# A change to a kernel

A Trainium2 kernel in Tile for eight cores. Each change is traced through the code before it is run; then its result is given, and at the end why.

## The inputs

From the reference program:

~~~python
kernel_name = 'mk_seq_postln_d1_jaxref_r4_a0f94d'
_drawn_inputs = setup_float32
def setup_float32(seed: int=0):
    np.random.seed(seed)
    _w = jnp.asarray
    def _L0_attn_setup():
        import math
        import jax, jax.numpy as jnp
        import numpy as np
        D = 256
        NH = 16
        DH = D // NH
        def _rope(q, k, base=10000.0):
            half = q.shape[-1] // 2
            freqs = jnp.arange(half, dtype=q.dtype) / half
            theta = 1.0 / base ** freqs
            t = jnp.arange(q.shape[-2], dtype=q.dtype)
            ang = t[:, None] * theta[None, :]
            cos = jnp.cos(ang)[None, None, :, :]
            sin = jnp.sin(ang)[None, None, :, :]
            def rot(x):
                x1, x2 = (x[..., :half], x[..., half:])
                return jnp.concatenate([x1 * cos - x2 * sin, x1 * sin + x2 * cos], axis=-1)
            return (rot(q), rot(k))
        key = jax.random.key(0)
        k1, k2, k3 = jax.random.split(key, 3)
        x = jax.random.normal(k1, (2, 512, D), dtype=jnp.float32)
        s = 1.0 / math.sqrt(D)
        W_qkv = jax.random.normal(k2, (D, 3 * D), dtype=jnp.float32) * s
        W_o = jax.random.normal(k3, (D, D), dtype=jnp.float32) * s
        return {'x': x, 'W_qkv': W_qkv, 'W_o': W_o}
    _L0_attn_in = _L0_attn_setup()
    def _L0_ffn_setup():
        import jax, jax.numpy as jnp
        import numpy as np
        IN_DIM = 256
        OUT_DIM = 256
        NUM_EXPERTS = 8
        TOP_K = 2
        key = jax.random.key(0)
        ks = jax.random.split(key, 5)
        s = 1.0 / np.sqrt(IN_DIM)
        x = jax.random.normal(ks[0], (4, 512, IN_DIM), dtype=jnp.float32)
        Wg = jax.random.uniform(ks[1], (IN_DIM, NUM_EXPERTS), jnp.float32, -s, s)
        bg = jnp.zeros((NUM_EXPERTS,), jnp.float32)
        We = jax.random.uniform(ks[2], (NUM_EXPERTS, OUT_DIM, IN_DIM), jnp.float32, -s, s)
        be = jax.random.uniform(ks[3], (NUM_EXPERTS, OUT_DIM), jnp.float32, -s, s)
        return {'x': x, 'Wg': Wg, 'bg': bg, 'We': We, 'be': be}
    _L0_ffn_in = _L0_ffn_setup()
    _d = {'L0_attn_x': _L0_attn_in['x'], 'L0_attn_W_qkv': _L0_attn_in['W_qkv'], 'L0_attn_W_o': _L0_attn_in['W_o'], 'L0_ffn_Wg': _L0_ffn_in['Wg'], 'L0_ffn_bg': _L0_ffn_in['bg'], 'L0_ffn_We': _L0_ffn_in['We'], 'L0_ffn_be': _L0_ffn_in['be']}
    _x0 = _d['L0_attn_x']
    _d['L0_attn_x'] = jax.random.normal(jax.random.fold_in(jax.random.key(0), 1), (16, 1024, 256), dtype=_x0.dtype)
    del _x0
    return _d
def setup_float32(seed=0):
    import zlib
    import numpy as np
    out = dict(_drawn_inputs(seed))
    spreads = {'L0_ffn_bg': (0.0, 0.1)}
    factors = {}
    for name, (base, spread) in spreads.items():
        noise = np.random.default_rng([zlib.crc32(name.encode()), seed]).standard_normal(out[name].shape)
        drawn = base * np.exp(spread * noise) if base else spread * noise
        out[name] = jnp.asarray(drawn.astype(out[name].dtype))
    for name, factor in factors.items():
        out[name] = (out[name] * factor).astype(out[name].dtype)
    return out
def setup_inputs():
    return {k: jnp.asarray(v).astype(jnp.bfloat16) for k, v in setup_float32(0).items()}
~~~

## The kernel

This version passes the check below.

~~~python
import numpy as np
import ml_dtypes
import concourse.bass as bass
import concourse.tile as tile
from concourse import mybir
from concourse.mybir import ActivationFunctionType as AF
from concourse.mybir import AluOpType as ALU
BF = mybir.dt.bfloat16
F32 = mybir.dt.float32
NB, T, D, NH, NE = 2, 1024, 256, 16, 8
LO, HI = 1e-30, 1e20
NT = T // 128
ET = mybir.EngineType
ORDERED = {ET.PE, ET.DVE, ET.Activation, ET.Pool, ET.SP}
def input_shard_spec():
    return {"L0_attn_x": (("core_a", "core_b", "hbm"), None, None)}
def _const_table():
    p = np.arange(128)
    d = p % 16
    theta = 1.0 / (10000.0 ** ((d // 2) / 8.0))
    ang = np.arange(T)[None, :] * theta[:, None]
    cos = np.cos(ang)
    sin = np.where(d % 2 == 0, -1.0, 1.0)[:, None] * np.sin(ang)
    ident = np.eye(128)
    small = ident
    even = ((p // 16) % 2 == 0).astype(np.float64)
    msk = np.stack([even, 1.0 - even], axis=1)
    return (
        np.concatenate([small, msk], axis=1).astype(ml_dtypes.bfloat16),
        np.concatenate([cos, sin], axis=1).astype(ml_dtypes.bfloat16),
    )
def kernel(tc, ins, outs):
    nc = tc.nc
    x_in, wqkv_in, wo_in = ins["L0_attn_x"], ins["L0_attn_W_qkv"], ins["L0_attn_W_o"]
    wg_in, bg_in, we_in, be_in = ins["L0_ffn_Wg"], ins["L0_ffn_bg"], ins["L0_ffn_We"], ins["L0_ffn_be"]
    out = outs[0]
    small_np, cs_np = _const_table()
    small_d = nc.inline_tensor(small_np, name="small_consts")
    cs_d = nc.inline_tensor(cs_np, name="rope_consts")
    PSUM = bass.MemoryType.PSUM
    with (
        tc.tile_pool(name="const", bufs=1) as cp,
        tc.tile_pool(name="work", bufs=5) as wp,
        tc.tile_pool(name="probs", bufs=23) as pp,
        tc.tile_pool(name="dram", bufs=1, space=bass.MemoryType.DRAM) as dp,
        tc.tile_pool(name="ps_s", bufs=3, space=PSUM) as ps_s,
        tc.tile_pool(name="ps_m", bufs=2, space=PSUM) as ps_m,
    ):
        wqk = pp.tile([128, 2, 512], BF, tag="p", name="wqk")
        wvv = cp.tile([128, 2, 256], BF, name="wvv")
        wsw = pp.tile([128, 2, 512], BF, tag="p", name="wsw")
        wpm = cp.tile([128, 2, 512], BF, name="wpm")
        sm = cp.tile([128, 128 + 2], BF, name="sm")
        cs = cp.tile([128, 2, T], BF, name="cs")
        wox = cp.tile([128, 2, 264], BF, name="wox")
        wo = wox[:, :, 0:256]
        wg = cp.tile([128, 2, NE], BF, name="wg")
        be = cp.tile([NE, D], BF, name="be")
        bgr = cp.tile([1, NE], BF, name="bgr")
        weT = cp.tile([128, 2, NE, D], BF, name="weT")
        xv = [x_in[b].rearrange("(t p) d -> p t d", p=128) for b in range(NB)]
        xs = [cp.tile([128, NT, 264], BF, name=f"x{b}") for b in range(NB)]
        for b in range(NB):
            nc.gpsimd.memset(xs[b][:, :, 256:264], 0.0)
        we_nat = [pp.tile([128, 2, 2, D], BF, tag="p", name="we") for _ in range(4)]
        nc.sync.dma_start(out=xs[0][:, 0:2, 0:256], in_=xv[0][:, 0:2, :])
        nc.scalar.dma_start(out=wqk[:], in_=wqkv_in[:, 0:512].rearrange("(k p) o -> p k o", p=128))
        nc.scalar.dma_start(out=wvv[:], in_=wqkv_in[:, 512:768].rearrange("(k p) o -> p k o", p=128))
        nc.sync.dma_start(out=sm[:], in_=small_d[:, :])
        csv = cs_d[:, :].rearrange("p (c t) -> p c t", c=2)
        nc.scalar.dma_start(out=cs[:, :, 0:256], in_=csv[:, :, 0:256])
        nc.scalar.dma_start(out=cs[:, :, 256:T], in_=csv[:, :, 256:T])
        for c in range(1, 4):
            nc.sync.dma_start(out=xs[0][:, 2 * c : 2 * c + 2, 0:256], in_=xv[0][:, 2 * c : 2 * c + 2, :])
        nc.sync.dma_start(out=wo, in_=wo_in[:, :].rearrange("(k p) o -> p k o", p=128))
        nc.sync.dma_start(out=wg[:], in_=wg_in[:, :].rearrange("(k p) e -> p k e", p=128))
        nc.sync.dma_start(out=be[:], in_=be_in[:, :])
        nc.sync.dma_start(out=bgr[:], in_=bg_in[:].unsqueeze(0))
        wev = we_in[:, :, :].rearrange("e (c p) i -> p e c i", p=128)
        for i in range(4):
            nc.sync.dma_start(out=we_nat[i][:], in_=wev[:, 2 * i : 2 * i + 2, :, :])
        for c in range(4):
            nc.sync.dma_start(out=xs[1][:, 2 * c : 2 * c + 2, 0:256], in_=xv[1][:, 2 * c : 2 * c + 2, :])
        ident = sm[:, 0:128]
        mskb = sm[:, 128:130]
        msk = cp.tile([128, 2], F32, name="msk")
        neg1 = cp.tile([128, 128], BF, name="neg1")
        warm = cp.tile([128, 1], F32, name="warm")
        mhalf = cp.tile([128, 1], F32, name="mhalf")
        gs = cp.tile([128, 2, NE], F32, name="gs")
        nc.gpsimd.memset(neg1[:], -1.0)
        nc.gpsimd.memset(mhalf[:], -0.5)
        nc.vector.memset(warm[:], 0.0)
        nc.scalar.activation(warm[:], warm[:], AF.Exp)
        xT = [cp.tile([128, 2, T], BF, name=f"xT{b}") for b in range(NB)]
        qT = [cp.tile([128, 2, T], BF, name=f"qT{b}") for b in range(NB)]
        kM = [[cp.tile([128, 2, T], BF, name=f"k{m}{b}") for m in range(2)] for b in range(NB)]
        va = [cp.tile([128, NT, NH, 17], BF, name=f"va{b}") for b in range(NB)]
        for b in range(NB):
            nc.gpsimd.memset(va[b][:, :, :, 16:17], 1.0)
        rdx = cp.tile([128, NB * NT * NH + 2], F32, name="rden")
        rden = rdx[:, 0 : NB * NT * NH].rearrange("p (t h) -> p t h", h=NH)
        obufs = {}
        every = dp.tile([8, NB * NT, 128, D], BF, name="every")
        wv = wqk[:].rearrange("p k (h s d) -> p k h s d", s=2, d=8)
        pv = wpm[:].rearrange("p k (h d s) -> p k h d s", s=2, d=8)
        sv = wsw[:].rearrange("p k (h d s) -> p k h d s", s=2, d=8)
        for k in range(2):
            for i in range(2):
                nc.vector.tensor_copy(pv[:, k, :, :, i], wv[:, k, :, i, :])
                (nc.gpsimd if i else nc.vector).tensor_copy(sv[:, k, :, :, i], wv[:, k, :, 1 - i, :])
        nc.vector.tensor_copy(msk[:], mskb)
        LAT, DLAT, SAFE = 220.0, 130.0, 450.0
        clk = dict(pe=0.0, dve=0.0, pool=0.0, act=0.0)
        bank = [0.0, 0.0]
        INF = float("inf")
        ents = []
        running = []
        nest = [0]
        class Ent:
            def __init__(self, gen, prio, long=False):
                self.gen, self.prio, self.alive = gen, prio, True
                self.nxt = next(gen)
                ents.append(self)
        final = []
        def resume(e):
            running.append(e)
            try:
                e.nxt = next(e.gen)
            except StopIteration:
                e.alive = False
                ents.remove(e)
            running.remove(e)
        def fill_dve(until):
            if nest[0]:
                return
            nest[0] += 1
            while True:
                best = None
                for e in ents:
                    if e.nxt[0] == "dve" and e not in running:
                        st = max(clk["dve"], e.nxt[1])
                        if best is None or (st, e.prio()) < best[:2]:
                            best = (st, e.prio(), e)
                if tail[0] and best is not None:
                    for e in ents:
                        if e in final and e.nxt[0] == "dve" and e not in running and e.nxt[1] < best[0] + best[2].nxt[2]:
                            best = (max(clk["dve"], e.nxt[1]), 0, e)
                if best is None or best[0] + best[2].nxt[2] > until + 60:
                    break
                resume(best[2])
            nest[0] -= 1
        def dve(cost, after):
            fill_dve(after)
            clk["dve"] = max(clk["dve"], after) + cost
            return clk["dve"]
        def pool(cost, after):
            clk["pool"] = max(clk["pool"], after) + cost
            return clk["pool"]
        TICK, HOT, WANT = 3413.0, 3060.0, 1.15
        ticks = {-1: 0.0}
        lag = [0.0]
        def idle_to(t):
            if t > clk["pe"]:
                lag[0] += (t - clk["pe"]) * WANT
                clk["pe"] = t
        def pe(cost, cols=None):
            cols = 1.9 * cost if cols is None else cols
            n = int(clk["pe"] // TICK)
            took = cost if ticks.get(n - 1, 0.0) >= HOT else 1.6 * cost
            clk["pe"] += took
            n = int(clk["pe"] // TICK)
            ticks[n] = ticks.get(n, 0.0) + cols
            lag[0] = max(lag[0] + took * WANT - cols, -600.0)
            return clk["pe"]
        def mtile(shape, dtype, name):
            i = min(range(len(bank)), key=lambda n: bank[n])
            assert bank[i] < INF
            bank[i] = INF
            if i < 2:
                return ps_m.tile(shape, dtype, tag="m", name=name), i
            return ps_s.tile(shape, dtype, tag="s", name=name), i
        spare = [None, 0.0]
        def warm_mm(out, n):
            nc.tensor.matmul(out, lhsT=neg1[:], rhs=cs[:, 0, 0:n], start=True, stop=True, skip_group_check=True)
            lag[0] = min(lag[0], 2000.0)
            return pe(n / 1.93, n)
        def keep_warm(limit):
            if tail[0] or lag[0] < limit:
                return
            if spare[0] is not None and spare[1] <= clk["pe"]:
                warm_mm(spare[0][:, 0, :, :], 512)
            elif min(bank) <= clk["pe"]:
                w, i = mtile([128, 512], F32, "warmup")
                bank[i] = warm_mm(w[:], 512)
        def free(i, t):
            bank[i] = t + 300.0
        longs = [0]
        tail = [False]
        def qkv(b, c):
            early = b == 0 and c == 0
            double = b == 0 and c < 2
            eng = nc.vector if double else nc.gpsimd
            sl = slice(c * 256, (c + 1) * 256)
            seq = list(due)
            prior = seq[: max(0, seq.index((b, c)) - 1)] if (b, c) in seq else []
            yield "pe", 0.0, 270.0, True, False, lambda: not any(key in chunk and chunk[key].alive for key in prior)
            tp, bk = mtile([128, 2, 256], BF, "tp")
            for i in range(2):
                for k in range(2):
                    nc.tensor.transpose(tp[:, k, i * 128 : (i + 1) * 128], xs[b][:, 2 * c + i, k * 128 : (k + 1) * 128], ident)
            t = pe(270)
            if early:
                nc.scalar.copy(xT[b][:, :, sl], tp[:])
                t += 700
            else:
                nc.vector.tensor_copy(xT[b][:, :, sl], tp[:])
                t = dve(330, t + LAT)
            free(bk, t)
            tx = t + LAT
            kr = wp.tile([128, 2, 256], BF, tag="kr", name="kr", bufs=2)
            raws = []
            tk = [0.0, 0.0]
            for s in range(2):
                for h in range(2 if double else 1):
                    yield "pe", tx, 270.0, True
                    ps, bk = mtile([128, 2, 256], F32, "ab")
                    for v in range(2):
                        w, g = ((wpm, wsw)[v], h) if double else (wpm, v)
                        col = s * 256 + g * 128
                        if v:
                            yield "pe", 0.0, 270.0, False
                        for k in range(2):
                            nc.tensor.matmul(ps[:, v, :], lhsT=w[:, k, col : col + 128], rhs=xT[b][:, k, sl], start=k == 0, stop=k == 1)
                        t = pe(265)
                    if double:
                        tt = wp.tile([128, 2, 256], BF, tag="rt", name="rt", bufs=2)
                        t = dve(600, t + LAT)
                        nc.vector.tensor_tensor(out=tt[:], in0=ps[:], in1=cs[:, :, sl], op=ALU.mult)
                        free(bk, t)
                        dst = kr[:, h, :] if s else qT[b][:, h, sl]
                        eng.tensor_tensor(out=dst, in0=tt[:, 0, :], in1=tt[:, 1, :], op=ALU.add)
                        tk[s] = dve(200, t + DLAT)
                    else:
                        raw = wp.tile([128, 2, 256], BF, tag="raw", name="raw", bufs=4)
                        t = dve(600, t + LAT)
                        nc.vector.tensor_copy(raw[:], ps[:])
                        free(bk, t)
                        swp = wp.tile([128, 2, 256], BF, tag="swp", name="swp", bufs=4)
                        for i in range(2):
                            nc.sync.dma_start(out=swp[i::2], in_=raw[1 - i :: 2])
                        raws.append((raw, swp, t + 3500))
            yield "pe", tx, 270.0, True
            ps, bk = mtile([128, 2, 256], F32, "vp")
            for i in range(2):
                tt = 2 * c + i
                if i:
                    yield "pe", 0.0, 270.0, False
                for k in range(2):
                    nc.tensor.matmul(ps[:, i, :], lhsT=xT[b][:, k, tt * 128 : (tt + 1) * 128], rhs=wvv[:, k, :], start=k == 0, stop=k == 1)
                t = pe(265)
            if early:
                t += 900
            else:
                t = dve(600, t + LAT)
            (nc.scalar.copy if early else nc.vector.tensor_copy)(va[b][:, 2 * c : 2 * c + 2, :, 0:16], ps[:].rearrange("p i (h d) -> p i h d", d=16))
            free(bk, t)
            for s, (raw, swp, ts) in enumerate(raws):
                tt = wp.tile([128, 2, 2, 256], BF, tag="rt2", name="rt2", bufs=2)
                for v, src in ((0, raw), (1, swp)):
                    yield "dve", ts if v else 0.0, 335.0
                    t = dve(335, ts if v else 0.0)
                    nc.vector.tensor_tensor(out=tt[:, v], in0=src[:], in1=cs[:, v : v + 1, sl].to_broadcast([128, 2, 256]), op=ALU.mult)
                eng.tensor_tensor(out=kr[:] if s else qT[b][:, :, sl], in0=tt[:, 0], in1=tt[:, 1], op=ALU.add)
                tk[s] = pool(1105, t + LAT)
            for m in range(2):
                yield "dve", tk[1] + LAT, 265.0
                dve(265, tk[1] + LAT)
                nc.vector.tensor_scalar(out=kM[b][m][:, :, sl], in0=kr[:], scalar1=msk[:, m : m + 1], scalar2=None, op0=ALU.mult)
        def prep():
            for e in range(NE):
                yield "pe", 0.0, 270.0, True
                tp, bk = mtile([128, 2, 256], BF, "wt")
                for oc in range(2):
                    for k in range(2):
                        nc.tensor.transpose(tp[:, k, oc * 128 : (oc + 1) * 128], we_nat[e // 2][:, e % 2, oc, k * 128 : (k + 1) * 128], ident)
                t = dve(331, pe(270) + LAT)
                nc.vector.tensor_copy(weT[:, :, e, :], tp[:])
                free(bk, t)
        def prep_gate():
            woT = pp.tile([128, 2, 256], BF, tag="p", name="woT")
            yield "pe", 0.0, 270.0, True
            tp, bk = mtile([128, 2, 256], BF, "wt")
            for oc in range(2):
                for k in range(2):
                    nc.tensor.transpose(tp[:, oc, k * 128 : (k + 1) * 128], wo[:, k, oc * 128 : (oc + 1) * 128], ident)
            t = dve(331, pe(270) + LAT)
            nc.vector.tensor_copy(woT[:], tp[:])
            free(bk, t)
            yield "pe", t + SAFE, 200.0, True
            ps, bk = mtile([128, 4, NE], F32, "gp")
            for k in range(2):
                for oc in range(2):
                    nc.tensor.matmul(ps[:, k, :], lhsT=woT[:, oc, k * 128 : (k + 1) * 128], rhs=wg[:, oc, :], start=oc == 0, stop=oc == 1)
            for k in range(2):
                nc.tensor.matmul(ps[:, 2, :], lhsT=neg1[:], rhs=wg[:, k, :], start=k == 0, stop=k == 1)
            nc.tensor.matmul(ps[:, 3, :], lhsT=neg1[0:1, :], rhs=bgr[0:1, :], start=True, stop=True)
            t = dve(160, pe(200) + LAT)
            nc.vector.tensor_copy(wox[:, :, 256:264], ps[:, 0:2])
            nc.vector.tensor_copy(gs[:], ps[:, 2:4])
            free(bk, t)
        def pv_work(b, t, P, tr):
            n = max(1, 14 // (t + 1))
            order = [0, 1, 2, 3, 8, 9, 10, 11, 4, 5, 6, 7, 12, 13, 14, 15]
            cost = 17.0 * (t + 1)
            yield "pe", tr[0], cost * n, True, True
            pvb, bk = mtile([128, 512], F32, "pv")
            pv = pvb[:, 0 : NH * 17].rearrange("p (h d) -> p h d", d=17)
            longs[0] += 1
            for hi, h in enumerate(order):
                if hi and (hi % n == 0 or hi == 8):
                    if lag[0] > 300 and not tail[0]:
                        warm_mm(pvb[:, 272:512], 240)
                    yield "pe", tr[hi // 8], cost * n, False
                g, j, par = h // 8, (h % 8) // 2, h % 2
                for kb in range(t + 1):
                    nc.tensor.matmul(pv[:, h, :], lhsT=P[kb][j // 2][:, j % 2, g * 2 + par, :], rhs=va[b][:, kb, h, :], start=kb == 0, stop=kb == t)
                pe(cost, cost)
                if hi % 8 == 7:
                    held[0] -= t + 1
            pv_end(b, t, pv, bk)
            longs[0] -= 1
        def pv_end(b, t, pv, bk):
            bt = b * NT + t
            td = dve(165, clk["pe"] + LAT)
            nc.vector.reciprocal(rden[:, bt, :], pv[:, :, 16])
            ybf = wp.tile([128, NH, 16], BF, name="ybf")
            td = dve(335, td + DLAT)
            nc.vector.tensor_tensor(out=ybf[:], in0=pv[:, :, 0:16], in1=rden[:, bt, :].unsqueeze(2).to_broadcast([128, NH, 16]), op=ALU.mult)
            free(bk, td)
            normed[0] += 1
            if normed[0] == NB * NT - 1:
                Ent(guard_most(td), lambda: 9)
            if normed[0] == NB * NT:
                Ent(guard(td), lambda: 9)
            post_q.append((bt, post_work(b, t, ybf, td + SAFE)))
            admit()
        last = {}
        normed = [0]
        def guard_most(t):
            end = (NB * NT - 1) * NH
            for i, op in enumerate((ALU.max, ALU.min)):
                yield "dve", t, 310.0
                dve(310, t)
                nc.vector.tensor_reduce(out=rdx[:, end + NH + i : end + NH + i + 1], in_=rdx[:, 0:end], op=op, axis=mybir.AxisListType.X)
        def guard(t):
            end = (NB * NT - 1) * NH
            rv = rdx[:, end : end + NH + 2]
            ext = wp.tile([128, 2], F32, name="ext", bufs=1)
            yield "dve", t, 160.0
            nc.vector.tensor_reduce(out=ext[:, 0:1], in_=rv, op=ALU.max, axis=mybir.AxisListType.X)
            nc.vector.tensor_reduce(out=ext[:, 1:2], in_=rv, op=ALU.min, axis=mybir.AxisListType.X)
            t1 = dve(160, t)
            yield "dve", t1 + DLAT, 140.0
            nc.vector.tensor_scalar(out=ext[:, 0:1], in0=ext[:, 0:1], scalar1=HI, scalar2=None, op0=ALU.is_le)
            nc.vector.tensor_scalar(out=ext[:, 1:2], in0=ext[:, 1:2], scalar1=LO, scalar2=None, op0=ALU.is_ge)
            t1 = dve(140, t1 + DLAT)
            yield "dve", t1 + DLAT, 70.0
            t1 = dve(70, t1 + DLAT)
            nc.vector.tensor_tensor(out=oblast[:, D : D + 1], in0=ext[:, 0:1], in1=ext[:, 1:2], op=ALU.mult)
        def judge():
            good = wp.tile([128, 1], BF, name="good", bufs=1)
            nc.vector.tensor_reduce(out=good[:], in_=lastslot[:, :, D], op=ALU.min, axis=mybir.AxisListType.X)
            ps, bk = mtile([1, 1], F32, "flag")
            nc.tensor.matmul(ps[:], lhsT=good[:], rhs=neg1[:, 0:1], start=True, stop=True)
            nc.vector.tensor_copy(verdict[:], ps[:])
        def pv_last(b, t, P, kbs, tr):
            first, final = len(kbs) > 1, len(kbs) == 1
            for n, kb in enumerate(kbs):
                yield "pe", tr[kb], 275.0, first and n == 0, False, lambda: first or not last["ent"].alive
                if first and n == 0:
                    last["pv"], last["bk"] = mtile([128, NH, 17], F32, "pv")
                for h in range(NH):
                    g, j, par = h // 8, (h % 8) // 2, h % 2
                    nc.tensor.matmul(
                        last["pv"][:, h, :],
                        lhsT=P[kb][j // 2][:, j % 2, g * 2 + par, :],
                        rhs=va[b][:, kb, h, :],
                        start=first and n == 0 and h == 0,
                        stop=final,
                        skip_group_check=True,
                    )
                pe(275, 275)
            held[0] -= 2 * len(kbs)
            if final:
                pv_end(b, t, last["pv"], last["bk"])
        def post_work(b, t, ybf, tr):
            bt = b * NT + t
            yield "pe", tr, 140.0, True
            yf = ybf[:].rearrange("p h d -> p (h d)")
            tp, bk = mtile([128, 2, 128], BF, "yt")
            for k in range(2):
                nc.tensor.transpose(tp[:, k, :], yf[:, k * 128 : (k + 1) * 128], ident)
            yT = wp.tile([128, 2, 128], BF, name="yT", bufs=2)
            t1 = dve(200, pe(140) + LAT)
            nc.vector.tensor_copy(yT[:], tp[:])
            free(bk, t1)
            yield "pe", t1 + SAFE, 330.0, True
            r, bk = mtile([128, 264], F32, "r")
            tsl = slice(t * 128, (t + 1) * 128)
            for k in range(2):
                nc.tensor.matmul(r[:], lhsT=yT[:, k, :], rhs=wox[:, k, :], start=k == 0, stop=False, skip_group_check=True)
            for k in range(2):
                nc.tensor.matmul(r[:, 256:264], lhsT=xT[b][:, k, tsl], rhs=wg[:, k, :], start=False, stop=k == 1, skip_group_check=True)
            rb = wp.tile([128, 264], F32, name="rb")
            t1 = dve(340, pe(330) + LAT)
            nc.vector.tensor_tensor(out=rb[:], in0=r[:], in1=xs[b][:, t, :], op=ALU.add)
            free(bk, t1)
            st = wp.tile([128, 6], F32, name="st")
            mv = wp.tile([128, 2], F32, name="mv")
            rs = wp.tile([128, 1], F32, name="rs")
            yield "dve", t1 + DLAT, 335.0
            t1 = dve(335, t1 + DLAT)
            nc.vector.bn_stats(st[:], rb[:, 0:256])
            yield "dve", t1 + DLAT, 80.0
            t1 = dve(80, t1 + DLAT)
            nc.vector.bn_aggr(mv[:], st[:])
            yield "dve", t1 + DLAT, 70.0
            t1 = dve(70, t1 + DLAT)
            rstd(rs, mv)
            tr = pool(505, t1 + LAT)
            lg = wp.tile([128, NE], F32, name="lg")
            yield "dve", t1, 140.0
            dve(140, t1)
            nc.vector.scalar_tensor_tensor(out=lg[:], in0=gs[:, 0, :], scalar=mv[:, 0:1], in1=rb[:, 256:264], op0=ALU.mult, op1=ALU.add)
            yield "dve", tr + LAT, 140.0
            t1 = dve(140, tr + LAT)
            nc.vector.scalar_tensor_tensor(out=lg[:], in0=lg[:], scalar=rs[:], in1=gs[:, 1, :], op0=ALU.mult, op1=ALU.subtract)
            m8 = wp.tile([128, 8], F32, name="m8")
            yield "dve", t1 + DLAT, 80.0
            t1 = dve(80, t1 + DLAT)
            nc.vector.max(m8[:], lg[:])
            nm = wp.tile([128, 1], F32, name="nm")
            yield "dve", t1 + DLAT, 70.0
            t1 = dve(70, t1 + DLAT)
            nc.vector.tensor_scalar(out=nm[:], in0=m8[:, 0:1], scalar1=-1.0, scalar2=None, op0=ALU.mult)
            x1 = wp.tile([128, 256], BF, name="x1", bufs=7)
            yield "dve", tr + LAT, 325.0
            tx = dve(325, tr + LAT)
            nc.vector.tensor_scalar(out=x1[:], in0=rb[:, 0:256], scalar1=mv[:, 0:1], scalar2=rs[:], op0=ALU.subtract, op1=ALU.mult)
            ge = wp.tile([128, NE], F32, name="ge")
            yield "act", t1 + LAT, 195.0
            clk["act"] = max(clk["act"], t1 + LAT) + 195
            t1 = clk["act"]
            nc.scalar.activation(ge[:], lg[:], AF.Exp, bias=nm[:], scale=1.0)
            gsum = wp.tile([128, 1], F32, name="gsum")
            gw = wp.tile([128, NE], F32, name="gw")
            yield "dve", t1 + LAT, 140.0
            t1 = dve(140, t1 + LAT)
            nc.vector.scalar_tensor_tensor(out=gw[:], in0=lg[:], scalar=m8[:, 1:2], in1=ge[:], op0=ALU.is_ge, op1=ALU.mult, accum_out=gsum[:])
            yield "dve", t1 + DLAT, 75.0
            t1 = dve(75, t1 + DLAT)
            nc.vector.reciprocal(gsum[:], gsum[:])
            gb = wp.tile([128, NE], BF, name="gb", bufs=7)
            ac = wp.tile([128, 256], F32, name="ac", bufs=3)
            final_tile = bt == NB * NT - 1
            if final_tile:
                x1T = wp.tile([128, 2, 128], BF, name="x1T", bufs=7)
                yield "pe", tx + SAFE, 140.0, True
                x1p, bk = mtile([128, 2, 128], BF, "x1p")
                for k in range(2):
                    nc.tensor.transpose(x1p[:, k, :], x1[:, k * 128 : (k + 1) * 128], ident)
                tp = pe(140)
                t2 = dve(200, tp + LAT)
                nc.vector.tensor_copy(x1T[:], x1p[:])
                free(bk, t2)
                gf = wp.tile([128, NE], F32, name="gf", bufs=1)
                tg = dve(133, t1 + DLAT)
                nc.vector.tensor_scalar(out=gf[:], in0=gw[:], scalar1=gsum[:], scalar2=None, op0=ALU.mult)
                t1 = dve(133, t1)
                nc.vector.tensor_copy(gb[:], gf[:])
                gT = wp.tile([NE, 128], BF, name="gT", bufs=7)
                part = [(0, 0), (0, 1), (1, 0), (1, 1)]
                acx = [ac2t[:, i, :] for ac2t in [pp.tile([128, 2, 256], F32, tag="p", name="ac2") for _ in range(2)] for i in range(2)]
                ta = td = tg
                for n, e2 in enumerate((0, 3, 1, 2)):
                    yield "pe", t2 + SAFE, 530.0, True
                    yp, bk = mtile([128, 2, 256], F32, "yp")
                    for k in range(2):
                        nc.tensor.matmul(yp[:], lhsT=x1T[:, k, :], rhs=weT[:, k, 2 * e2 : 2 * e2 + 2, :], start=k == 0, stop=k == 1)
                    tp = pe(530) + LAT
                    for i in range(2):
                        e = 2 * e2 + i
                        if e >= 5:
                            nc.scalar.activation(acx[e - 5], yp[:, i, :], AF.Copy, scale=gf[:, e : e + 1])
                            ta = max(ta, tp) + 300
                            if e == 7:
                                nc.gpsimd.tensor_tensor(out=acx[1], in0=acx[1], in1=acx[2], op=ALU.add)
                        else:
                            td = dve(396, max(td, tp)) + DLAT
                            nc.vector.scalar_tensor_tensor(out=ac[:], in0=yp[:, i, :], scalar=gf[:, e : e + 1], in1=x1[:] if e == 0 else ac[:], op0=ALU.mult, op1=ALU.add)
                    if e2 == 2:
                        nc.gpsimd.tensor_tensor(out=acx[1], in0=acx[0], in1=acx[1], op=ALU.add)
                    free(bk, max(td, ta))
                    if n == 1:
                        yield "pe", t1 + SAFE, 70.0, True
                        gp, bk = mtile([NE, 128], BF, "gtp")
                        nc.tensor.transpose(gp[:], gb[:], ident)
                        nc.vector.tensor_copy(gT[:], gp[:])
                        tq = dve(131, pe(70) + LAT)
                        free(bk, tq)
                        yield "pe", tq + SAFE, 140.0, True
                        bp, bk = mtile([128, 256], F32, "yp")
                        nc.tensor.matmul(bp[:], lhsT=gT[:], rhs=be[:], start=True, stop=True)
                        nc.scalar.copy(acx[3], bp[:])
                        nc.gpsimd.tensor_tensor(out=acx[1], in0=acx[1], in1=acx[3], op=ALU.add)
                        ta = max(ta, pe(140) + LAT) + 300
                        free(bk, ta)
                t1 = dve(335, max(td, ta + 1000)) + DLAT
                nc.vector.tensor_tensor(out=ac[:], in0=ac[:], in1=acx[1], op=ALU.add)
            else:
                yield "dve", t1 + DLAT, 133.0
                t1 = dve(133, t1 + DLAT)
                nc.vector.tensor_scalar(out=gb[:], in0=gw[:], scalar1=gsum[:], scalar2=None, op0=ALU.mult)
                yield "pe", max(t1, tx) + SAFE, 210.0, True
                x1p, bk = mtile([128, 3, 128], BF, "x1p")
                nc.tensor.transpose(x1p[0:NE, 2, :], gb[:], ident)
                for k in range(2):
                    nc.tensor.transpose(x1p[:, k, :], x1[:, k * 128 : (k + 1) * 128], ident)
                gT = wp.tile([NE, 128], BF, name="gT", bufs=7)
                t1 = pe(210)
                t2 = dve(131, t1 + LAT)
                nc.vector.tensor_copy(gT[:], x1p[0:NE, 2, :])
                x1T = wp.tile([128, 2, 128], BF, name="x1T", bufs=7)
                t1 = dve(200, t1 + LAT)
                nc.vector.tensor_copy(x1T[:], x1p[:, 0:2, :])
                free(bk, t1)
                gd = dp.tile([NE, 128], BF, name=f"gd{bt}", tag=f"gd{bt}")
                nc.sync.dma_start(out=gd[:], in_=gT[:])
                G = wp.tile([128, NE, 128], BF, name="G", bufs=3)
                nc.sync.dma_start(out=G[:], in_=gd[:].unsqueeze(0).to_broadcast([128, NE, 128]))
                tg = t2 + 7000
                xg = wp.tile([128, NE, 2, 128], BF, name="xg", bufs=3)
                tsc = []
                for i in range(4):
                    on_pool = i == 3 and not tail[0]
                    if on_pool:
                        tsc.append(pool(1150, tg))
                    else:
                        yield "dve", tg, 335.0
                        tsc.append(dve(335, tg))
                    (nc.gpsimd if on_pool else nc.vector).tensor_tensor(
                        out=xg[:, 2 * i : 2 * i + 2],
                        in0=x1T[:].unsqueeze(1).to_broadcast([128, 2, 2, 128]),
                        in1=G[:, 2 * i : 2 * i + 2, :].unsqueeze(2).to_broadcast([128, 2, 2, 128]),
                        op=ALU.mult,
                    )
                yield "pe", max(tsc) + SAFE, 400.0, True, True, lambda: not prep_ent[0].alive
                yp, bk = mtile([128, 256], F32, "yp")
                longs[0] += 1
                nc.tensor.matmul(yp[:], lhsT=gT[:], rhs=be[:], start=True, stop=False, skip_group_check=True)
                pe(133)
                for e in range(NE):
                    if e:
                        yield "pe", 0.0, 265.0, False
                    for k in range(2):
                        nc.tensor.matmul(yp[:], lhsT=xg[:, e, k, :], rhs=weT[:, k, e, :], start=False, stop=e == NE - 1 and k == 1, skip_group_check=True)
                    t1 = pe(265)
                t1 = dve(331, t1 + LAT)
                nc.vector.tensor_tensor(out=ac[:], in0=yp[:], in1=x1[:], op=ALU.add)
                free(bk, t1)
                longs[0] -= 1
            st2 = wp.tile([128, 6], F32, name="st2")
            mv2 = wp.tile([128, 2], F32, name="mv2")
            rs2 = wp.tile([128, 1], F32, name="rs2")
            yield "dve", t1 + DLAT, 335.0
            t1 = dve(335, t1 + DLAT)
            nc.vector.bn_stats(st2[:], ac[:])
            yield "dve", t1 + DLAT, 75.0
            t1 = dve(75, t1 + DLAT)
            nc.vector.bn_aggr(mv2[:], st2[:])
            yield "dve", t1 + DLAT, 70.0
            t1 = dve(70, t1 + DLAT)
            rstd(rs2, mv2)
            t1 = pool(505, t1 + LAT)
            late = bt >= NB * NT - 4
            if late:
                yield "dve", t1 + LAT, 325.0
                dve(325, t1 + LAT)
            else:
                pool(1189, 0.0)
            (nc.vector if late else nc.gpsimd).tensor_scalar(out=out_slot(bt), in0=ac[:], scalar1=mv2[:, 0:1], scalar2=rs2[:], op0=ALU.subtract, op1=ALU.mult)
            done_tile(bt)
            inflight[0] -= 1
            admit()
        def rstd(dst, mv):
            nc.vector.tensor_scalar(out=dst[:], in0=mv[:, 1:2], scalar1=1e-5, scalar2=None, op0=ALU.add)
            nc.gpsimd.tensor_tensor(out=dst[:], in0=dst[:], in1=mhalf[:], op=ALU.pow)
        post_q = []
        inflight = [0]
        def admit():
            while post_q and inflight[0] < 7:
                bt, gen = post_q.pop(0)
                inflight[0] += 1
                e = Ent(gen, lambda bt=bt: 2 + bt * 0.01)
                if bt == NB * NT - 1:
                    final.append(e)
        groups = [(0, 2), (2, 4), (4, 6), (6, 8), (8, 10), (10, 12), (12, 13), (13, 14), (14, 15), (15, 16)]
        cc_box = []
        prep_ent = []
        stores = []
        left = {i: hi - lo for i, (lo, hi) in enumerate(groups)}
        ov = out[:, :, :].rearrange("(r b) (t p) d -> r (b t) p d", b=NB, p=128)
        oblast = cp.tile([128, D + 8], BF, name="oblast")
        lastslot = cp.tile([128, 8, D + 8], BF, name="lastslot")
        nc.gpsimd.memset(oblast[:, D : D + 8], 1.0)
        verdict = cp.tile([1, 1], mybir.dt.int32, name="verdict")
        again = dp.tile([8, NB * NT, 128, D], BF, name="again")
        lastbuf = cp.tile([128, 8, 7, D], BF, name="lastbuf")
        lv = out[:, :, :].rearrange("(r b) (t p) d -> p r (b t) d", b=NB, p=128)
        def one_store():
            if stores:
                t, h = stores.pop(0)
                rs = slice(4 * h, 4 * h + 4)
                if t == NB * NT - 1:
                    nc.sync.dma_start(out=lv[:, rs, t, :], in_=lastslot[:, rs, 0:D])
                elif t >= 8:
                    nc.sync.dma_start(out=lv[:, rs, t, :], in_=lastbuf[:, rs, t - 8, :])
                else:
                    nc.sync.dma_start(out=ov[rs, t], in_=every[rs, t])
        def out_slot(bt):
            if bt == NB * NT - 1:
                return oblast[:, 0:D]
            for i, (lo, hi) in enumerate(groups):
                if lo <= bt < hi:
                    if i not in obufs:
                        obufs[i] = wp.tile([128, 2, D], BF, tag="ob", name="ob", bufs=4)
                    return obufs[i][:, bt - lo, :]
        def done_tile(bt):
            for i, (lo, hi) in enumerate(groups):
                if lo <= bt < hi:
                    left[i] -= 1
                    if left[i] == 0:
                        cc = cc_box[0]
                        if hi == NB * NT:
                            dst = lastslot[:]
                            inc = cc.remote_dma_broadcast_einops(dst, oblast[:], remote_sem=cc.sems[i], repeat="R p f -> S p R f")
                        elif lo >= 8:
                            dst = lastbuf[:, :, lo - 8 : hi - 8, :]
                            inc = cc.remote_dma_broadcast_einops(dst, obufs.pop(i)[:, 0 : hi - lo, :], remote_sem=cc.sems[i], repeat="R p t f -> S p R t f")
                        else:
                            dst = every[:, lo:hi]
                            inc = cc.remote_dma_broadcast_einops(dst, obufs.pop(i)[:, 0 : hi - lo, :], remote_sem=cc.sems[i], repeat="R p t f -> S R t p f", exact_deps=True)
                        cc.wait_inc(cc.sems[i], inc, acquire=[dst])
                        stores.extend((t, h) for t in range(lo, hi) for h in range(2))
        def norm(dst, src):
            st = wp.tile([128, 6], F32, name="st")
            mv = wp.tile([128, 2], F32, name="mv")
            rs = wp.tile([128, 1], F32, name="rs")
            nc.vector.bn_stats(st[:], src)
            nc.vector.bn_aggr(mv[:], st[:])
            rstd(rs, mv)
            nc.vector.tensor_scalar(out=dst, in0=src, scalar1=mv[:, 0:1], scalar2=rs[:], op0=ALU.subtract, op1=ALU.mult)
            return mv, rs
        def mt(shape, dtype):
            return ps_m.tile(shape, dtype, tag="m", name="safe")
        def safe_tile(b, t, dst):
            n = (t + 1) * 128
            tsl = slice(t * 128, n)
            ybf = wp.tile([128, NH, 16], BF, name="ybf")
            for h in range(NH):
                g, j, par = h // 8, (h % 8) // 2, h % 2
                rows = slice(32 * j, 32 * j + 32)
                sp = ps_s.tile([128, T], F32, tag="s", name="safe_s")
                for lo in range(0, n, 512):
                    hi = min(n, lo + 512)
                    nc.tensor.matmul(sp[:, lo:hi], lhsT=qT[b][rows, g, tsl], rhs=kM[b][par][rows, g, lo:hi], start=True, stop=True)
                sc = wp.tile([128, T], F32, tag="xg", name="safe_sc", bufs=3)
                nc.vector.tensor_copy(sc[:, 0:n], sp[:, 0:n])
                nc.gpsimd.affine_select(out=sc[:, tsl], in_=sc[:, tsl], pattern=[[-1, 128]], compare_op=ALU.is_ge, fill=-3.0e38, base=0, channel_multiplier=1)
                mx = wp.tile([128, 2], F32, name="mx")
                nc.vector.tensor_reduce(out=mx[:, 0:1], in_=sc[:, 0:n], op=ALU.max, axis=mybir.AxisListType.X)
                nc.vector.tensor_scalar(out=sc[:, 0:n], in0=sc[:, 0:n], scalar1=mx[:, 0:1], scalar2=None, op0=ALU.subtract)
                pb = pp.tile([128, T], BF, tag="p", name="safe_p")
                nc.scalar.activation(pb[:, 0:n], sc[:, 0:n], AF.Exp, scale=0.25)
                yps = mt([128, 17], F32)
                pt = pp.tile([128, T], BF, tag="p", name="safe_pt")
                for kb in range(t + 1):
                    tp = mt([128, 128], BF)
                    nc.tensor.transpose(tp[:], pb[:, kb * 128 : kb * 128 + 128], ident)
                    nc.vector.tensor_copy(pt[:, kb * 128 : kb * 128 + 128], tp[:])
                for kb in range(t + 1):
                    nc.tensor.matmul(yps[:], lhsT=pt[:, kb * 128 : kb * 128 + 128], rhs=va[b][:, kb, h, :], start=kb == 0, stop=kb == t)
                nc.vector.reciprocal(mx[:, 1:2], yps[:, 16:17])
                nc.vector.tensor_scalar(out=ybf[:, h, :], in0=yps[:, 0:16], scalar1=mx[:, 1:2], scalar2=None, op0=ALU.mult)
            yf = ybf[:].rearrange("p h d -> p (h d)")
            tp = mt([128, 2, 128], BF)
            for k in range(2):
                nc.tensor.transpose(tp[:, k, :], yf[:, k * 128 : (k + 1) * 128], ident)
            yT = wp.tile([128, 2, 128], BF, name="yT", bufs=2)
            nc.vector.tensor_copy(yT[:], tp[:])
            r = mt([128, 264], F32)
            for k in range(2):
                nc.tensor.matmul(r[:], lhsT=yT[:, k, :], rhs=wox[:, k, :], start=k == 0, stop=False, skip_group_check=True)
            for k in range(2):
                nc.tensor.matmul(r[:, 256:264], lhsT=xT[b][:, k, tsl], rhs=wg[:, k, :], start=False, stop=k == 1, skip_group_check=True)
            rb = wp.tile([128, 264], F32, name="rb")
            nc.vector.tensor_tensor(out=rb[:], in0=r[:], in1=xs[b][:, t, :], op=ALU.add)
            x1 = wp.tile([128, 256], BF, name="x1", bufs=7)
            mv, rs = norm(x1[:], rb[:, 0:256])
            lg = wp.tile([128, NE], F32, name="lg")
            nc.vector.scalar_tensor_tensor(out=lg[:], in0=gs[:, 0, :], scalar=mv[:, 0:1], in1=rb[:, 256:264], op0=ALU.mult, op1=ALU.add)
            nc.vector.scalar_tensor_tensor(out=lg[:], in0=lg[:], scalar=rs[:], in1=gs[:, 1, :], op0=ALU.mult, op1=ALU.subtract)
            m8 = wp.tile([128, 8], F32, name="m8")
            nc.vector.max(m8[:], lg[:])
            nm = wp.tile([128, 1], F32, name="nm")
            nc.vector.tensor_scalar(out=nm[:], in0=m8[:, 0:1], scalar1=-1.0, scalar2=None, op0=ALU.mult)
            ge = wp.tile([128, NE], F32, name="ge")
            nc.scalar.activation(ge[:], lg[:], AF.Exp, bias=nm[:], scale=1.0)
            gsum = wp.tile([128, 1], F32, name="gsum")
            gw = wp.tile([128, NE], F32, name="gw")
            nc.vector.scalar_tensor_tensor(out=gw[:], in0=lg[:], scalar=m8[:, 1:2], in1=ge[:], op0=ALU.is_ge, op1=ALU.mult, accum_out=gsum[:])
            nc.vector.reciprocal(gsum[:], gsum[:])
            gf = wp.tile([128, NE], F32, name="gf", bufs=1)
            nc.vector.tensor_scalar(out=gf[:], in0=gw[:], scalar1=gsum[:], scalar2=None, op0=ALU.mult)
            gb = wp.tile([128, NE], BF, name="gb", bufs=7)
            nc.vector.tensor_copy(gb[:], gf[:])
            tp = mt([128, 3, 128], BF)
            nc.tensor.transpose(tp[0:NE, 2, :], gb[:], ident)
            for k in range(2):
                nc.tensor.transpose(tp[:, k, :], x1[:, k * 128 : (k + 1) * 128], ident)
            gT = wp.tile([NE, 128], BF, name="gT", bufs=7)
            nc.vector.tensor_copy(gT[:], tp[0:NE, 2, :])
            x1T = wp.tile([128, 2, 128], BF, name="x1T", bufs=7)
            nc.vector.tensor_copy(x1T[:], tp[:, 0:2, :])
            yp = mt([128, 256], F32)
            nc.tensor.matmul(yp[:], lhsT=gT[:], rhs=be[:], start=True, stop=True)
            ac = wp.tile([128, 256], F32, name="ac", bufs=3)
            nc.vector.tensor_tensor(out=ac[:], in0=yp[:], in1=x1[:], op=ALU.add)
            for e in range(NE):
                yp = mt([128, 256], F32)
                for k in range(2):
                    nc.tensor.matmul(yp[:], lhsT=x1T[:, k, :], rhs=weT[:, k, e, :], start=k == 0, stop=k == 1)
                nc.vector.scalar_tensor_tensor(out=ac[:], in0=yp[:], scalar=gf[:, e : e + 1], in1=ac[:], op0=ALU.mult, op1=ALU.add)
            norm(dst, ac[:])
        tiles = [(b, t) for b in range(NB) for t in range(NT)]
        units = [(b, t, kb) for b, t in tiles for kb in [t] + list(range(t))]
        due = {(b, t // 2): u for u, (b, t, kb) in reversed(list(enumerate(units))) if u}
        due = dict(sorted(((k, u) for k, u in due.items() if k != (0, 0)), key=lambda i: i[1]))
        selects = []
        held = [0]
        u_now = [0]
        def emit_select(force=False):
            while selects and (force or max(clk["pool"], selects[0][1]) + 1033 <= clk["pe"] + 1500):
                pt, ready, box, p = selects.pop(0)
                box[p] = max(box[p], pool(1033, ready) + LAT)
                nc.gpsimd.affine_select(out=pt[:], in_=pt[:], pattern=[[0, 8], [1, 128]], compare_op=ALU.is_ge, fill=0.0, base=0, channel_multiplier=-1)
        def start_of(e):
            t = max(clk["pe"], e.nxt[1])
            if e.nxt[3]:
                t = max(t, min(bank))
                if len(e.nxt) > 4 and e.nxt[4] and longs[0]:
                    t = INF
                if len(e.nxt) > 5 and not e.nxt[5]():
                    t = INF
            return t
        def rank(e):
            p = e.prio()
            if e is last.get("ent") or e in final:
                return -100
            if tail[0]:
                return -p if p >= 2 else p
            return p if e.nxt[3] else p - 10
        def pick(now):
            best = None
            for e in ents:
                if tail[0] and final and e is not final[0] and final[0].alive and final[0].nxt[0] == "pe" and now + 1.6 * e.nxt[2] > final[0].nxt[1]:
                    continue
                if e.nxt[0] == "pe" and e not in running and start_of(e) <= now + 40:
                    if best is None or rank(e) < rank(best):
                        best = e
            return best
        def fill_pe(earliest, latest):
            while True:
                fill_dve(clk["pe"])
                emit_select()
                keep_warm(1200)
                e = pick(clk["pe"])
                if e is None:
                    if clk["pe"] >= earliest:
                        return
                    idle_to(min(clk["pe"] + 60, max(earliest, clk["pe"] + 1)))
                    keep_warm(200)
                    continue
                if clk["pe"] + e.nxt[2] > latest + 150 and clk["pe"] >= earliest and held[0] < 20:
                    return
                resume(e)
        def finish(e):
            while e.alive:
                if e.nxt[0] == "pe":
                    t = start_of(e)
                    if t == INF:
                        fill_pe(clk["pe"] + 100, clk["pe"] + 600)
                        continue
                    idle_to(t)
                fill_dve(clk["pe"])
                if e.alive:
                    resume(e)
        def act_stages():
            for e in list(ents):
                if e.nxt[0] == "act" and e.nxt[1] <= clk["act"] + 20:
                    resume(e)
        with tc.collective(replica_groups=[list(range(8))], shared_outs=[every[:], lastbuf[:], lastslot[:], again[:]], sems=len(groups) + 4) as cc, tc.manual_schedule(engines=ORDERED):
            cc_box.append(cc)
            chunk = {}
            first = Ent(qkv(0, 0), lambda: 0)
            finish(first)
            gate = Ent(prep_gate(), lambda: 1.3)
            lead = {(0, 1): 99, (0, 2): 8, (0, 3): 9, (1, 0): 14, (1, 1): 10, (1, 2): 8, (1, 3): 8}
            n = 0
            for key in due:
                if key == (0, 3):
                    prep_ent.append(Ent(prep(), lambda: 1.2 if u_now[0] > 5 else 4))
                chunk[key] = Ent(qkv(*key), lambda key=key, n=n: (1 if due[key] - u_now[0] <= lead[key] else 5) + n * 0.01)
                n += 1
            slot = [0.0, 0.0, 0.0]
            nslot = 0
            Ps = {}
            Pr = {}
            Kt = {}
            for u, (b, t, kb) in enumerate(units):
                u_now[0] = u
                if u % 2 == 0 or len(stores) > 6:
                    one_store()
                if u == 4:
                    finish(gate)
                if (b, t // 2) in chunk and kb == t and t % 2 == 0:
                    finish(chunk[(b, t // 2)])
                a, c = nslot % 3, (nslot + 1) % 3
                nslot += 2
                earliest = max(slot[a], slot[c])
                st = [ps_s.tile([128, 2, 4, 128], F32, tag="s", name="s") for _ in range(2)]
                spare[:] = [st[0], slot[a]]
                fill_pe(earliest, clk["act"] - 480 - LAT)
                idle_to(earliest)
                spare[0] = None
                for gi in range(4):
                    g, par = gi // 2, gi % 2
                    for j in range(4):
                        rows = slice(32 * j, 32 * j + 32)
                        nc.tensor.matmul(
                            st[j // 2][:, j % 2, gi, :],
                            lhsT=kM[b][par][rows, g, kb * 128 : (kb + 1) * 128],
                            rhs=qT[b][rows, g, t * 128 : (t + 1) * 128],
                            start=True,
                            stop=True,
                        )
                ts = pe(480, 512) + LAT
                box = Pr.setdefault((b, t), [0.0, 0.0])
                P = []
                for p in range(2):
                    act_stages()
                    pt = pp.tile([128, 2, 4, 128], BF, tag="p", name="p")
                    clk["act"] = max(clk["act"], ts) + 904
                    nc.scalar.activation(pt[:], st[p][:], AF.Exp, scale=0.25)
                    slot[(a, c)[p]] = clk["act"] + LAT
                    box[p] = max(box[p], clk["act"] + LAT)
                    if kb == t:
                        selects.append((pt, clk["act"] + LAT, box, p))
                    P.append(pt)
                    Kt.setdefault((b, t), {})[kb] = clk["act"] + LAT
                held[0] += 2
                Ps.setdefault((b, t), {})[kb] = P
                if b == NB - 1 and t == NT - 1:
                    if kb >= t - 2 and kb < t:
                        emit_select(force=True)
                        kbs = [t] + list(range(t - 1)) if kb == t - 2 else [t - 1]
                        Kt[b, t][t] = max(box)
                        e = Ent(pv_last(b, t, Ps[b, t], kbs, Kt[b, t]), lambda kb=kb: 1 + kb * 0.01)
                        last.setdefault("parts", []).append(e)
                        last.setdefault("ent", e)
                elif (kb == t - 1) or t == 0:
                    emit_select(force=True)
                    Ent(pv_work(b, t, Ps.pop((b, t)), box), lambda u=u: 1.5 + u * 0.001)
            bank.extend(slot)
            tail[0] = True
            for e in list(last["parts"]):
                finish(e)
            umodel = dict(clk)
            while ents:
                act = [e for e in ents if e.nxt[0] == "act"]
                for e in act:
                    if e.nxt[1] <= max(clk["pe"], clk["act"]):
                        resume(e)
                fill_pe(clk["pe"] + 60, INF)
            while stores:
                one_store()
            judge()
            count = nc.values_load(verdict[0:1, 0:1], min_val=-128, max_val=0)
            with tc.If(count > -128):
                for q in range(4):
                    ob = pp.tile([128, 4, D], BF, tag="p", name="ob2")
                    for i in range(4):
                        safe_tile((4 * q + i) // NT, (4 * q + i) % NT, ob[:, i, :])
                    sem = cc.sems[len(groups) + q]
                    sl = slice(4 * q, 4 * q + 4)
                    inc = cc.remote_dma_broadcast_einops(again[:, sl], ob[:], remote_sem=sem, repeat="R p t f -> S R t p f", exact_deps=True)
                    cc.wait_inc(sem, inc, acquire=[again[:, sl]])
                    for t in range(4 * q, 4 * q + 4):
                        nc.sync.dma_start(out=ov[:, t], in_=again[:, t])
~~~

## The check

Each version is built for the chip and then run in the instruction-level simulator with its race detector on. The run must end, and the outputs must be finite and agree with the reference within bounds. A version can fail by a data race, a semaphore race, a deadlock, NaN or inf, wrong values, a read of memory that it has not written, or a refusal by the build. The simulator fills memory that was never written with NaN and refuses most reads of bytes that still belong to an earlier tile. Tile gives a tile its slot at its first write; tiles of one tag take their slots in the order in which the code first writes them, while other ready work may be reordered; a deadlock over slots is found when the kernel is built. The race detector takes semaphore waits and drains, with what follows from them, as order. Queue order serves between TensorE's matmuls and transposes, except in the row-tile case below; on another engine it does not order a compute instruction's write after an earlier compute instruction's read, whatever the distance. It also counts as data races, when nothing orders them, two engines on one PSUM bank and 32-partition quadrant, reads included; two matmuls from different row tiles of one tiling mode into one bank and quadrant; and two Pool instructions in which different Q7 cores both read or both write the same 16 partitions, the cores being counted from each operand's start partition. A wait on an engine's compute instruction covers its earlier compute instructions. Most reads of SBUF or PSUM bytes last written under another tensor's name are refused, padding included.

## Change 1, to the kernel above

~~~diff
--- before.py
+++ after.py
@@ -743,7 +743,7 @@
                     nc.tensor.matmul(yp[:], lhsT=x1T[:, k, :], rhs=weT[:, k, e, :], start=k == 0, stop=k == 1)
                 nc.vector.scalar_tensor_tensor(out=ac[:], in0=yp[:], scalar=gf[:, e : e + 1], in1=ac[:], op0=ALU.mult, op1=ALU.add)
             norm(dst, ac[:])
-        tiles = [(b, t) for b in range(NB) for t in range(NT)]
+        tiles = [(0, 0), (0, 1), (0, 2), (0, 3), (0, 4), (0, 5), (1, 0), (1, 1), (0, 6), (1, 2), (1, 3), (1, 4), (1, 5), (0, 7), (1, 6), (1, 7)]
         units = [(b, t, kb) for b, t in tiles for kb in [t] + list(range(t))]
         due = {(b, t // 2): u for u, (b, t, kb) in reversed(list(enumerate(units))) if u}
         due = dict(sorted(((k, u) for k, u in due.items() if k != (0, 0)), key=lambda i: i[1]))
~~~

### Trace

1. One hunk. It replaces the row-major `tiles` list by a hand-written order: (0,0)-(0,5), (1,0), (1,1), (0,6), (1,2)-(1,5), (0,7), (1,6), (1,7). Touched indirectly are `units`, `due`, the order of `chunk`, `prep` and post entries, the `obufs` slots (tag "ob", 4), the "p" slots (23), the `cc.sems[i]` order and `stores`. No shape or bank changes.

2. Is every tile present once? Batch 0 has t = 0-5, 6, 7; batch 1 has 0, 1, 2-5, 6, 7. That is 16, and units total 72 as before. The last is still (1,7), which `if b == NB - 1 and t == NT - 1` needs.

3. First units of chunks by hand: (0,1) at u=3, (0,2) at 10, (1,0) at 21, (0,3) at 24, (1,1) at 31, (1,2) at 38, (1,3) at 57. (0,0) first enters at u=1 and is filtered out. All seven keys exist in `lead`, and `if key == (0, 3)` still creates `prep`, now after (1,0).

4. Can a score or PV matmul read q, k or v before they are written? `finish(chunk[(b, t // 2)])` runs at `kb == t and t % 2 == 0`. Within each batch t rises, so (1,0) finishes chunk (1,0) at u=21, and (0,6) finishes (0,3) at u=24. (0,7) comes after (0,6), and (1,6) finishes (1,3) at 57. Each kb ≤ t is covered. Closed.

5. Do chunks deadlock on `raw`/`swp` (4 each, two per chunk)? `prior = seq[: max(0, seq.index((b, c)) - 1)]` uses the new `due` order, so at most two neighbouring chunks are open. (0,1) remains first in `due` and alone there uses `wsw`, so the weight slot in "p" is released early as before.

6. "p" slots: after (0,5) and the short tiles little is held. (1,5) leaves up to 12, and four (0,7) units bring 20. (0,7) leaves 16, and two (1,6) units bring 20. At that count `held[0] < 20` fails, so `fill_pe` goes on resuming whatever can be picked, and PV halves return t+1 slots each. One further unit reaches 22 of 23. A 24th would need PV unpickable for a whole unit. The PV condition is ready data, a free bank and `longs[0]` zero, and the open long entry can itself be picked. A cycle is possible only if PV waits on work behind the blocked exp, such as scores past it; nothing forces that.

7. Guard: `normed[0] == NB * NT - 1` starts `guard_most` over columns 0-239, which are bt 0-14. All of those must have reciprocals by then. bt 15 is last in `units`, its PV comes in two parts and the second waits on the first, while (1,6) precedes it by eight units. The count names no tile number, so bt 7 coming late does not matter.

8. Broadcast groups: (6,8) now closes after bt 13's PV. `left[i]` counts, so g3 is sent when bt 7 ends, with its own `cc.sems[3]`; nothing assumes rising i. All cores trace the same order. Stores are appended only after `wait_inc`, and choose `every`, `lastbuf` or `lastslot` by t. Closed.

9. "ob" slots: expected first writes are g0, g1, g2, g4 (bt 8), g3 (bt 6), g5, g6, g7, g8 (bt 14). g3 holds its slot from bt 6 until bt 7. With four slots, g3, g5, g6 and g7 fit; g8 needs a released one. Could bt 14's write precede bt 7's end? If slots rotate, that would block DVE for ever. bt 7 enters post work about seven units ahead of bt 14 and has the lower `2 + bt * 0.01`. Only in the tail does `rank` prefer the higher bt, by when bt 7 has had about 15 units. Were slots taken from the free ones, g5's would serve.

10. If bt 6 finished before bt 8, g7 would be the one to meet g3's slot, with bt 13 ahead of bt 7. bt 8's PV starts about nine units before bt 6's, and its only extra gate, `not prep_ent[0].alive`, should be open: eight steps of 270 at priority 1.2 since u=6. So bt 8 writes first.

11. Overtaking in post work: bt 7 outranks bt 10-13 on PE. Rings `xg`, `G` and `ac` have 3 slots, so a DVE write could stall while overtaken posts hold all three. By the time bt 7's PV ends, bt 10-12 are several tiles old; only bt 13 is near. The risk is left open but small.

12. No memory access loses its writer. The riskiest point is group (6,8) holding an "ob" slot across four tiles, closed by `bufs=4` and bt 7's head start. If it failed, it would be a slot deadlock at build. A pass is forecast.

Verdict before the run: it passes the check (chance of passing: 69 in 100).

### Result

The version deadlocked.

~~~text
concourse.bass_interp.DeadlockException: Deadlock detected!
Tile yT_960 (needed by I-961, InstTensorCopy from kernel.py::406) is waiting for a slot of tag 'yT' (without tag= or offset=, a tile's tag is its name) of pool 'work' (bufs=2); all of that tag's slots are held by yT_927, yT_955.
Tile r_992 (needed by I-993, InstMatmult from kernel.py::412) is waiting for a slot of tag 'm' of pool 'ps_m' (bufs=2); all of that tag's slots are held by tp_985, yt_957.
If the tiles on a line above must be live at the same time, raise bufs= for their tag or give some of them another tag.
Core 0, ins I-990, InstTensorCopy from kernel.py::217 deadlocked waiting for instruction I-961, InstTensorCopy from kernel.py::406 to start in instruction I-990
Core 0, ins I-994, InstMatmult from kernel.py::412 deadlocked waiting for instruction I-993, InstMatmult from kernel.py::412 to start in instruction I-994
Core 0, ins I-995, InstMatmult from kernel.py::414 deadlocked waiting for instruction I-994, InstMatmult from kernel.py::412 to start in instruction I-995
Core 0, ins I-996, InstMatmult from kernel.py::414 deadlocked waiting for instruction I-995, InstMatmult from kernel.py::414 to start in instruction I-996
Core 0, ins I-996, InstMatmult from kernel.py::414 deadlocked waiting for instruction I-994, InstMatmult from kernel.py::412 to start in instruction I-996
Core 0, ins I-998, InstTensorTensor from kernel.py::417 deadlocked waiting for instruction I-994, InstMatmult from kernel.py::412 to complete in instruction I-998
Core 0, ins I-998, InstTensorTensor from kernel.py::417 deadlocked waiting for instruction I-996, InstMatmult from kernel.py::414 to complete in instruction I-998
Core 0, ins I-998, InstTensorTensor from kernel.py::417 deadlocked waiting for instruction I-990, InstTensorCopy from kernel.py::217 to start in instruction I-998
[cut]
~~~

## Trying a fix

No trace step counts `yT`. I-961, a copy from `yt_957`, waits because `yT_927` and `yT_955` fill its two slots. I-990, the `xT` copy from `tp_985`, follows on the ordered DVE queue. The `r` matmul I-993 needs an "m" slot, and those are `tp_985` and `yt_957`. It likely reads `yT_927`, so the circle closes. The generator may start three transposes before the first `r`: after the `yT` copy it yields `t1 + SAFE`, and only `inflight[0] < 7` limits tiles. The new `tiles` literal moves chunks and short tiles, which likely bunched three; the cut message does not name tiles. A repair must bound open `yT` tiles by their slots. Bounding entry keeps the order; the final tile is exempt, because `pick` may hold others for it. `safe_tile` shares the tag.

~~~diff
--- before.py
+++ after.py
@@ -397,10 +397,11 @@
         def post_work(b, t, ybf, tr):
             bt = b * NT + t
-            yield "pe", tr, 140.0, True
+            yield "pe", tr, 140.0, True, False, lambda: bt == NB * NT - 1 or yopen[0] < 3
+            yopen[0] += 1
             yf = ybf[:].rearrange("p h d -> p (h d)")
             tp, bk = mtile([128, 2, 128], BF, "yt")
             for k in range(2):
                 nc.tensor.transpose(tp[:, k, :], yf[:, k * 128 : (k + 1) * 128], ident)
-            yT = wp.tile([128, 2, 128], BF, name="yT", bufs=2)
+            yT = wp.tile([128, 2, 128], BF, name="yT", bufs=4)
             t1 = dve(200, pe(140) + LAT)
             nc.vector.tensor_copy(yT[:], tp[:])
@@ -414,4 +415,5 @@
                 nc.tensor.matmul(r[:, 256:264], lhsT=xT[b][:, k, tsl], rhs=wg[:, k, :], start=False, stop=k == 1, skip_group_check=True)
             rb = wp.tile([128, 264], F32, name="rb")
+            yopen[0] -= 1
             t1 = dve(340, pe(330) + LAT)
             nc.vector.tensor_tensor(out=rb[:], in0=r[:], in1=xs[b][:, t, :], op=ALU.add)
@@ -599,4 +601,5 @@
         post_q = []
         inflight = [0]
+        yopen = [0]
         def admit():
             while post_q and inflight[0] < 7:
@@ -698,5 +701,5 @@
             for k in range(2):
                 nc.tensor.transpose(tp[:, k, :], yf[:, k * 128 : (k + 1) * 128], ident)
-            yT = wp.tile([128, 2, 128], BF, name="yT", bufs=2)
+            yT = wp.tile([128, 2, 128], BF, name="yT", bufs=4)
             nc.vector.tensor_copy(yT[:], tp[:])
             r = mt([128, 264], F32)
~~~

At most three ordinary tiles and the final one hold `yT`, so four slots always suffice and I-961 finds one. Two more slots cost 1024 bytes per partition; the counted total becomes about 212480 of about 212,800, which should fit narrowly. A held tile keeps its `ybf` longer, and that tag has five slots. The first message may also hide a shortage of `xg`, `G` or "ob" slots under the new order, which is the larger risk. Chance of passing: 57 in 100.

The patched version passed the check.

The pass confirms that `yT` was short and that `xg`, `G` and "ob" deadlock nowhere in this order; the patched version was not run on a chip. The patch cures the fault and keeps the new `tiles`. It gives up two `yT` slots' space and a fourth ordinary post's early transposes. Neither the gate nor `bufs=4` was tested alone, and that batch order bunched the tiles stays likely. The bound on open `yT` tiles is enough but not, as the fix said, a must: a third copy may wait safely while the `r` matmul can still get its "m" slot. `xg` and `G` could be counted likewise.

## Why change 1 failed

The rule, from the message: a tile whose tag has every slot held waits, and so does all work behind its first write on an ordered engine. It deadlocks when the reads that would free a slot themselves need work behind that write. Here the `r` matmul needs an "m" slot, and both are freed only by DVE copies that wait: I-961 itself and I-990 behind it. The scheduler models PSUM banks through `bank`, but before the patch it had no count for `yT`. In the row-major order only timing kept this circle from closing.

On a chip. The build stops while the instructions are being ordered, so no program exists and nothing reaches a chip.

The trace in hindsight. Step 11 went wrong. It listed "Rings `xg`, `G` and `ac` have 3 slots" and left out the tighter ring, `yT = wp.tile([128, 2, 128], BF, name="yT", bufs=2)`. It looked at overtaking late in the run, near bt 7 and bt 13, and called the risk small.

The lines that would have shown it: the first stage ends at `yield "pe", t1 + SAFE, 330.0, True`, and `pick` may resume another post's first stage meanwhile; only then does `r, bk = mtile([128, 264], F32, "r")` ask for the bank.

Step 3 computed the new due numbers correctly but never combined them with `lead`, so the changed ranking of chunks against posts went unexamined: chunk (1,0), due at 21 with `lead` 14, ranks above posts from unit 7. Step 1's list of what the order touches indirectly names the "ob" and "p" slots but not `yT`, and step 6 treated slot pressure only for tag "p". Step 12 named tag "ob" as the riskiest; the patched version keeps this order and passes with four "ob" slots, so the conclusion of step 9 holds.

To carry over. When a tile order feeds a hand-written scheduler's priorities, recompute when each chunk becomes urgent, and for every small ring held across a `yield`, here `yT` with two slots, check that a condition rather than timing limits how many entries hold one, or that the reads which free a slot need nothing queued behind the waiting write.
